# Start-up phase of a hand-synchronised macaron retention kernel: input load order, placement of two weight splits on the Pool queue, and PE warm-up matmuls

A Trainium2 kernel in raw Bass, reviewed for correctness before it was run.

## The reference

~~~python
import numpy as np
import jax
import jax.numpy as jnp
def _softmax(x, axis=-1):
    return jax.nn.softmax(x, axis=axis)
def _gelu(x):
    return jax.nn.gelu(x, approximate=True)
def _silu(x):
    return jax.nn.silu(x)
def _sigmoid(x):
    return jax.nn.sigmoid(x)
def _layernorm(x, axis=-1, eps=1e-05):
    m = jnp.mean(x, axis=axis, keepdims=True)
    v = jnp.var(x, axis=axis, keepdims=True)
    return (x - m) / jnp.sqrt(v + eps)
def _scatter_add(tgt, idx, src, axis=0):
    return tgt.at[idx].add(src)
def _segment_sum(src, seg, n):
    return jax.ops.segment_sum(src, seg, n)
kernel_name = 'mk_macaron_d1_jaxref_r4_d825e9'
def setup_inputs(seed: int=0):
    np.random.seed(seed)
    _w = jnp.asarray
    def _L0_attn_setup():
        import jax, jax.numpy as jnp
        import numpy as np
        NUM_HEADS = 8
        CHUNK = 64
        def _retention(q, k, v):
            B, Hn, L, DK = q.shape
            DV = v.shape[-1]
            C = CHUNK
            N = L // C
            dt = q.dtype
            gamma = (1.0 - jnp.exp2(-5.0 - jnp.arange(Hn, dtype=jnp.float32))).astype(dt)
            q = q * DK ** (-0.5)
            idx = jnp.arange(C)
            diff = idx[:, None] - idx[None, :]
            D = jnp.where(diff >= 0, gamma[:, None, None] ** diff, 0.0).astype(dt)
            decay_q = (gamma[:, None] ** (idx[None, :] + 1)).astype(dt)
            decay_k = (gamma[:, None] ** (C - 1 - idx[None, :])).astype(dt)
            decay_s = (gamma ** C).astype(dt)
            def to_chunks(x):
                return jnp.moveaxis(x.reshape(B, Hn, N, C, -1), 2, 0)
            qs, ks, vs = map(to_chunks, (q, k, v))
            def step(S, x):
                qc, kc, vc = x
                attn = jnp.einsum('bhid,bhjd->bhij', qc, kc) * D
                o_intra = jnp.einsum('bhij,bhje->bhie', attn, vc)
                o_inter = jnp.einsum('bhid,bhde->bhie', qc * decay_q[None, :, :, None], S)
                S_new = decay_s[None, :, None, None] * S + jnp.einsum('bhjd,bhje->bhde', kc * decay_k[None, :, :, None], vc)
                return (S_new, o_intra + o_inter)
            S0 = jnp.zeros((B, Hn, DK, DV), dt)
            _, o = jax.lax.scan(step, S0, (qs, ks, vs))
            return jnp.moveaxis(o, 0, 2).reshape(B, Hn, L, DV)
        def _xavier(key, fan_in, fan_out, gain=2 ** (-2.5)):
            limit = gain * np.sqrt(6.0 / (fan_in + fan_out))
            return jax.random.uniform(key, (fan_in, fan_out), jnp.float32, -limit, limit)
        key = jax.random.key(seed)
        k0, k1, k2, k3, k4 = jax.random.split(key, 5)
        B, L, D = (2, 1024, 256)
        return {'hidden_states': jax.random.normal(k0, (B, L, D), jnp.float32), 'rel_pos': jnp.zeros((1,), jnp.float32), 'Wq': _xavier(k1, D, D), 'Wk': _xavier(k2, D, D), 'Wv': _xavier(k3, D, D), 'Wo': _xavier(k4, D, D)}
    _L0_attn_in = _L0_attn_setup()
    def _L0_ffn_setup():
        import jax, jax.numpy as jnp
        import numpy as np
        DIM = 256
        def _reference_tuple_inner(x, W_r, W_k, W_v, mu_r, mu_k):
            B, T, C = x.shape
            x_prev = jnp.concatenate([jnp.zeros((B, 1, C), x.dtype), x[:, :-1, :]], axis=1)
            xr = mu_r * x + (1.0 - mu_r) * x_prev
            xk = mu_k * x + (1.0 - mu_k) * x_prev
            r = jax.nn.sigmoid(jnp.einsum('btc,dc->btd', xr, W_r))
            k = jnp.einsum('btc,dc->btd', xk, W_k)
            k_act = jnp.square(jax.nn.relu(k))
            out = r * jnp.einsum('btc,dc->btd', k_act, W_v)
            new_state = x[:, -1, :]
            return (out, new_state)
        key = jax.random.key(seed)
        ks = jax.random.split(key, 6)
        B, T, C = (8, 512, DIM)
        x = jax.random.normal(ks[0], (B, T, C), dtype=jnp.float32)
        s = 1.0 / np.sqrt(C)
        W_r = jax.random.uniform(ks[1], (C, C), jnp.float32, -s, s)
        W_k = jax.random.uniform(ks[2], (C, C), jnp.float32, -s, s)
        W_v = jax.random.uniform(ks[3], (C, C), jnp.float32, -s, s)
        mu_r = jax.random.uniform(ks[4], (C,), jnp.float32)
        mu_k = jax.random.uniform(ks[5], (C,), jnp.float32)
        return {'x': x, 'W_r': W_r, 'W_k': W_k, 'W_v': W_v, 'mu_r': mu_r, 'mu_k': mu_k}
    _L0_ffn_in = _L0_ffn_setup()
    _d = {'L0_attn_hidden_states': _L0_attn_in['hidden_states'], 'L0_attn_rel_pos': _L0_attn_in['rel_pos'], 'L0_attn_Wq': _L0_attn_in['Wq'], 'L0_attn_Wk': _L0_attn_in['Wk'], 'L0_attn_Wv': _L0_attn_in['Wv'], 'L0_attn_Wo': _L0_attn_in['Wo'], 'L0_ffn_W_r': _L0_ffn_in['W_r'], 'L0_ffn_W_k': _L0_ffn_in['W_k'], 'L0_ffn_W_v': _L0_ffn_in['W_v'], 'L0_ffn_mu_r': _L0_ffn_in['mu_r'], 'L0_ffn_mu_k': _L0_ffn_in['mu_k']}
    _x0 = _d['L0_attn_hidden_states']
    _d['L0_attn_hidden_states'] = jax.random.normal(jax.random.fold_in(jax.random.key(seed), 1), (1, 4096, 256), dtype=_x0.dtype)
    del _x0
    return _d
def reference(L0_attn_hidden_states, L0_attn_rel_pos, L0_attn_Wq, L0_attn_Wk, L0_attn_Wv, L0_attn_Wo, L0_ffn_W_r, L0_ffn_W_k, L0_ffn_W_v, L0_ffn_mu_r, L0_ffn_mu_k):
    def _L0_attn_ref(hidden_states, rel_pos, Wq, Wk, Wv, Wo):
        import jax, jax.numpy as jnp
        import numpy as np
        NUM_HEADS = 8
        CHUNK = 64
        def _retention(q, k, v):
            B, Hn, L, DK = q.shape
            DV = v.shape[-1]
            C = CHUNK
            N = L // C
            dt = q.dtype
            gamma = (1.0 - jnp.exp2(-5.0 - jnp.arange(Hn, dtype=jnp.float32))).astype(dt)
            q = q * DK ** (-0.5)
            idx = jnp.arange(C)
            diff = idx[:, None] - idx[None, :]
            D = jnp.where(diff >= 0, gamma[:, None, None] ** diff, 0.0).astype(dt)
            decay_q = (gamma[:, None] ** (idx[None, :] + 1)).astype(dt)
            decay_k = (gamma[:, None] ** (C - 1 - idx[None, :])).astype(dt)
            decay_s = (gamma ** C).astype(dt)
            def to_chunks(x):
                return jnp.moveaxis(x.reshape(B, Hn, N, C, -1), 2, 0)
            qs, ks, vs = map(to_chunks, (q, k, v))
            def step(S, x):
                qc, kc, vc = x
                attn = jnp.einsum('bhid,bhjd->bhij', qc, kc) * D
                o_intra = jnp.einsum('bhij,bhje->bhie', attn, vc)
                o_inter = jnp.einsum('bhid,bhde->bhie', qc * decay_q[None, :, :, None], S)
                S_new = decay_s[None, :, None, None] * S + jnp.einsum('bhjd,bhje->bhde', kc * decay_k[None, :, :, None], vc)
                return (S_new, o_intra + o_inter)
            S0 = jnp.zeros((B, Hn, DK, DV), dt)
            _, o = jax.lax.scan(step, S0, (qs, ks, vs))
            return jnp.moveaxis(o, 0, 2).reshape(B, Hn, L, DV)
        def _xavier(key, fan_in, fan_out, gain=2 ** (-2.5)):
            limit = gain * np.sqrt(6.0 / (fan_in + fan_out))
            return jax.random.uniform(key, (fan_in, fan_out), jnp.float32, -limit, limit)
        B, L, Dm = hidden_states.shape
        Hd = Dm // NUM_HEADS
        q = (hidden_states @ Wq).reshape(B, L, NUM_HEADS, Hd).transpose(0, 2, 1, 3)
        k = (hidden_states @ Wk).reshape(B, L, NUM_HEADS, Hd).transpose(0, 2, 1, 3)
        v = (hidden_states @ Wv).reshape(B, L, NUM_HEADS, Hd).transpose(0, 2, 1, 3)
        o = _retention(q, k, v)
        o = o.transpose(0, 2, 1, 3).reshape(B, L, Dm)
        return o @ Wo
    def _L0_ffn_ref(x, W_r, W_k, W_v, mu_r, mu_k):
        import jax, jax.numpy as jnp
        import numpy as np
        DIM = 256
        def _reference_tuple_inner(x, W_r, W_k, W_v, mu_r, mu_k):
            B, T, C = x.shape
            x_prev = jnp.concatenate([jnp.zeros((B, 1, C), x.dtype), x[:, :-1, :]], axis=1)
            xr = mu_r * x + (1.0 - mu_r) * x_prev
            xk = mu_k * x + (1.0 - mu_k) * x_prev
            r = jax.nn.sigmoid(jnp.einsum('btc,dc->btd', xr, W_r))
            k = jnp.einsum('btc,dc->btd', xk, W_k)
            k_act = jnp.square(jax.nn.relu(k))
            out = r * jnp.einsum('btc,dc->btd', k_act, W_v)
            new_state = x[:, -1, :]
            return (out, new_state)
        return _reference_tuple_inner(x, W_r, W_k, W_v, mu_r, mu_k)[0]
    x = L0_attn_hidden_states
    x = x + 0.5 * _L0_ffn_ref(_layernorm(x, axis=-1), L0_ffn_W_r, L0_ffn_W_k, L0_ffn_W_v, L0_ffn_mu_r, L0_ffn_mu_k)
    x = x + _L0_attn_ref(_layernorm(x, axis=-1), L0_attn_rel_pos, L0_attn_Wq, L0_attn_Wk, L0_attn_Wv, L0_attn_Wo)
    x = x + 0.5 * _L0_ffn_ref(_layernorm(x, axis=-1), L0_ffn_W_r, L0_ffn_W_k, L0_ffn_W_v, L0_ffn_mu_r, L0_ffn_mu_k)
    return x
_drawn_inputs = setup_inputs
def setup_inputs(seed=0):
    import zlib
    import numpy as np
    out = dict(_drawn_inputs(seed))
    spreads = {}
    factors = {'L0_ffn_W_r': 3.173, 'L0_ffn_mu_r': 6.381}
    for name, (base, spread) in spreads.items():
        noise = np.random.default_rng([zlib.crc32(name.encode()), seed]).standard_normal(out[name].shape)
        drawn = base * np.exp(spread * noise) if base else spread * noise
        out[name] = jnp.asarray(drawn.astype(out[name].dtype))
    for name, factor in factors.items():
        out[name] = (out[name] * factor).astype(out[name].dtype)
    return out
~~~

## The kernel before

This version passed the check below.

~~~python
from contextlib import ExitStack
import numpy as np
import concourse.bass as bass
from concourse import mybir
F32 = mybir.dt.float32
F32R = mybir.dt.float32r
ALU = mybir.AluOpType
ACT = mybir.ActivationFunctionType
P = 128
D = 256
G = D // P
TILES = 2
BT = TILES * P
HEADS = 8
HD = D // HEADS
HG = P // HD
EPS = 1e-5
FFN1, RET, FFN2 = 0, 1, 2
def build(nc, x_in, weights, mu_in, ident_in, decay_in, decq_in, deck_in, gstate_in, mask_in, x_out):
    tokens = x_in.shape[0]
    NB = tokens // BT
    x_blocks = x_in.rearrange("(n t p) c -> n p t c", t=TILES, p=P)
    out_blocks = x_out.rearrange("(n t p) c -> n p t c", t=TILES, p=P)
    with ExitStack() as ctx:
        def sb(name, shape, dt=F32):
            return ctx.enter_context(nc.sbuf_tensor(name, [P] + shape, dt))
        def ring(name, count, shape, dt=F32):
            return [sb(f"{name}_{k}", shape, dt) for k in range(count)]
        def sem(name):
            return ctx.enter_context(nc.semaphore(name))
        def sem3(name):
            return [sem(f"{name}_{s}") for s in ("ffn1", "ret", "ffn2")]
        W_R, W_K, W_V, W_Q, W_KEY, W_VAL, W_O = range(7)
        w_f32 = [sb(f"w_f32_{w}", [G, D]) for w in range(7)]
        w_hi = [sb(f"w_hi_{w}", [G, D], F32R) for w in range(7)]
        w_lo = [sb(f"w_lo_{w}", [G, D], F32R) for w in range(7)]
        mu = sb("mu", [2, G])
        ident = sb("ident", [P])
        decay = sb("decay", [HG, G, P])
        decq = sb("decq", [G, BT])
        deck = sb("deck", [BT // P, D])
        gstate = sb("gstate", [G, HD])
        mask = sb("mask", [G, HG, HD])
        exponent = sb("exponent", [TILES])
        eps = sb("eps", [TILES])
        minus_one = sb("minus_one", [TILES])
        x0 = ring("x0", 4, [TILES, D])
        x1 = ring("x1", 2, [TILES, D])
        x2 = ring("x2", 2, [TILES, D])
        y = ring("y", 2, [TILES, D])
        stats = [ring(f"stats_{s}", 2, [TILES, 6]) for s in range(3)]
        moments = [ring(f"moments_{s}", 2, [TILES, 2]) for s in range(3)]
        var_eps = [ring(f"var_eps_{s}", 2, [TILES]) for s in range(3)]
        minus_mean = [ring(f"minus_mean_{s}", 2, [TILES]) for s in range(3)]
        rstd = [ring(f"rstd_{s}", 2, [TILES]) for s in range(3)]
        shift = [ring(f"shift_{s}", 2, [TILES]) for s in range(3)]
        xn = [ring(f"xn_{s}", 2, [TILES, D]) for s in range(3)]
        def ffn(name, count, shape, dt=F32):
            return {f: ring(f"{name}_{f}", count, shape, dt) for f in (FFN1, FFN2)}
        xnT = ffn("xnT", 2, [G, BT + 1])
        dT = ffn("dT", 2, [G, BT])
        xkT, xrT = ffn("xkT", 2, [G, BT]), ffn("xrT", 2, [G, BT])
        xk_hi, xk_lo = ffn("xk_hi", 2, [G, BT], F32R), ffn("xk_lo", 2, [G, BT], F32R)
        xr_hi, xr_lo = ffn("xr_hi", 2, [G, BT], F32R), ffn("xr_lo", 2, [G, BT], F32R)
        reluT, sqT = ffn("reluT", 1, [G, BT]), ffn("sqT", 1, [G, BT])
        ka_hi, ka_lo = ffn("ka_hi", 1, [G, BT], F32R), ffn("ka_lo", 1, [G, BT], F32R)
        rgate, gatedx = ffn("rgate", 1, [TILES, D]), ffn("gatedx", 1, [TILES, D])
        xa_hi, xa_lo = sb("xa_hi", [G, BT], F32R), sb("xa_lo", [G, BT], F32R)
        qT, kT = sb("qT", [G, BT]), sb("kT", [G, BT])
        vrow, krow = sb("vrow", [TILES, D]), sb("krow", [TILES, D])
        attn = [sb(f"attn_{r}", [G, TILES, P]) for r in range(HG)]
        state = [sb(f"state_{c}", [G, HD]) for c in range(TILES)]
        state_dec = [sb(f"state_dec_{c}", [G, HD]) for c in range(TILES)]
        state_bd = [sb(f"state_bd_{c}", [G, HG, HD]) for c in range(TILES)]
        o_hi, o_lo = sb("o_hi", [G, BT], F32R), sb("o_lo", [G, BT], F32R)
        bank = [ctx.enter_context(nc.psum_tensor(f"bank{b}", [P, 512], F32)) for b in range(8)]
        def halves(b):
            return bank[b][:].rearrange("p (g t) -> p g t", g=2)
        B_T = {FFN1: 2, RET: 3, FFN2: 5}
        B_HID, B_GATE, B_OUT = {FFN1: 3, FFN2: 5}, {FFN1: 6, FFN2: 6}, {FFN1: 0, FFN2: 5}
        B_Q, B_KEY, B_VAL, B_KROW = 7, 3, 0, 3
        B_SCORES = (1, 7, 4, 2)
        B_OT, B_U, B_Y = 2, (0, 7), 2
        w_loaded = [sem(f"w_loaded{w}") for w in range(7)]
        ident_loaded, mu_loaded = sem("ident_loaded"), sem("mu_loaded")
        tables_loaded = sem("tables_loaded")
        w_hi_ready = [sem(f"w_hi_ready{w}") for w in range(7)]
        w_lo_ready = [sem(f"w_lo_ready{w}") for w in range(7)]
        halo_zeroed, state_zeroed = sem("halo_zeroed"), sem("state_zeroed")
        constants_set = sem("constants_set")
        x0_loaded = [sem(f"x0_loaded{k}") for k in range(len(x0))]
        y_stored = [sem(f"y_stored{k}") for k in range(len(y))]
        stats_ready, moments_ready = sem3("stats_ready"), sem3("moments_ready")
        var_ready, minus_mean_ready = sem3("var_ready"), sem3("minus_mean_ready")
        rstd_ready, shift_ready = sem3("rstd_ready"), sem3("shift_ready")
        xn_ready = sem3("xn_ready")
        xnT_psum = sem3("xnT_psum")
        halo_ready, xnT_ready = sem3("halo_ready"), sem3("xnT_ready")
        d_ready = sem3("d_ready")
        xk_ready, xr_ready = sem3("xk_ready"), sem3("xr_ready")
        xk_hi_ready, xr_hi_ready = sem3("xk_hi_ready"), sem3("xr_hi_ready")
        xk_lo_ready, xr_lo_ready = sem3("xk_lo_ready"), sem3("xr_lo_ready")
        hid_psum, gate_psum, out_psum = sem3("hid_psum"), sem3("gate_psum"), sem3("out_psum")
        relu_ready, gate_ready = sem3("relu_ready"), sem3("gate_ready")
        sq_ready = sem3("sq_ready")
        ka_hi_ready, ka_lo_ready = sem3("ka_hi_ready"), sem3("ka_lo_ready")
        gated = sem3("gated")
        xout_ready = sem3("xout_ready")
        xa_hi_ready, xa_lo_ready = sem("xa_hi_ready"), sem("xa_lo_ready")
        q_psum, key_psum, val_psum, krow_psum = sem("q_psum"), sem("key_psum"), sem("val_psum"), sem("krow_psum")
        q_ready, key_ready, val_ready, krow_ready = sem("q_ready"), sem("key_ready"), sem("val_ready"), sem("krow_ready")
        scores_psum = sem("scores_psum")
        attn_ready = [sem(f"attn_ready{r}") for r in range(HG)]
        inter_done = [sem(f"inter_done{c}") for c in range(TILES)]
        intra_done = sem("intra_done")
        u_psum = [sem(f"u_psum{c}") for c in range(TILES)]
        state_scaled = [sem(f"state_scaled{c}") for c in range(TILES)]
        state_ready = [sem(f"state_ready{c}") for c in range(TILES)]
        state_bd_ready = [sem(f"state_bd_ready{c}") for c in range(TILES)]
        o_hi_ready, o_lo_ready = sem("o_hi_ready"), sem("o_lo_ready")
        y_psum = sem("y_psum")
        def outside(n):
            return not 0 <= n < NB
        def split(engine, w):
            engine.wait_ge(w_loaded[w], 16)
            engine.tensor_copy(w_hi[w][:], w_f32[w][:]).then_inc(w_hi_ready[w], 1)
            engine.wait_ge(w_hi_ready[w], 1)
            engine.tensor_tensor(w_lo[w][:], w_f32[w][:], w_hi[w][:].bitcast(F32), ALU.subtract).then_inc(w_lo_ready[w], 1)
        block = ctx.enter_context(nc.Block())
        @block.sync
        def _(sp):
            def load_x(n):
                if outside(n):
                    return
                sp.wait_ge(xout_ready[FFN1], max(n - len(x0) + 1, 0))
                sp.dma_start(x0[n % len(x0)][:], x_blocks[n]).then_inc(x0_loaded[n % len(x0)], 16)
            def load_w(w):
                sp.dma_start(w_f32[w][:], weights[w].rearrange("(g p) d -> p g d", g=G)).then_inc(w_loaded[w], 16)
            def store_y(n):
                if outside(n):
                    return
                sp.wait_ge(xout_ready[FFN2], n + 1)
                sp.dma_start(out_blocks[n], y[n % 2][:]).then_inc(y_stored[n % 2], 16)
            load_x(0)
            load_w(W_K)
            load_w(W_R)
            load_w(W_V)
            load_x(1)
            for w in (W_Q, W_KEY, W_VAL, W_O):
                load_w(w)
            for table, source in ((decq, decq_in), (deck, deck_in), (gstate, gstate_in), (mask, mask_in), (decay, decay_in)):
                sp.dma_start(table[:], source).then_inc(tables_loaded, 16)
            for n in range(2, len(x0)):
                load_x(n)
            for n in range(NB + 4):
                load_x(n + len(x0))
                store_y(n - 4)
            for k in range(len(y)):
                sp.wait_ge(y_stored[k], 16 * NB // 2)
        @block.gpsimd
        def _(pool):
            def inverse_std(s, n):
                if outside(n):
                    return
                m = moments[s][n % 2]
                pool.wait_ge(moments_ready[s], 2 * n + 2)
                pool.tensor_tensor(var_eps[s][n % 2][:], m[:, :, 1], eps[:], ALU.add).then_inc(var_ready[s], 1)
                pool.tensor_tensor(minus_mean[s][n % 2][:], m[:, :, 0], minus_one[:], ALU.mult).then_inc(minus_mean_ready[s], 1)
                pool.wait_ge(xn_ready[s], max(2 * (n - 1), 0))
                pool.wait_ge(var_ready[s], n + 1)
                pool.tensor_tensor(rstd[s][n % 2][:], var_eps[s][n % 2][:], exponent[:], ALU.pow).then_inc(rstd_ready[s], 1)
                pool.wait_ge(rstd_ready[s], n + 1)
                pool.wait_ge(minus_mean_ready[s], n + 1)
                pool.tensor_tensor(shift[s][n % 2][:], minus_mean[s][n % 2][:], rstd[s][n % 2][:], ALU.mult).then_inc(shift_ready[s], 1)
            def xr_low(f, n):
                if outside(n):
                    return
                pool.wait_ge(xr_hi_ready[f], n + 1)
                pool.tensor_tensor(xr_lo[f][n % 2][:], xrT[f][n % 2][:], xr_hi[f][n % 2][:].bitcast(F32),
                                   ALU.subtract).then_inc(xr_lo_ready[f], 1)
            def spread_state(c, n):
                if outside(n):
                    return
                pool.wait_ge(state_ready[c], n + 1)
                pool.wait_ge(inter_done[1 - c], n + c)
                pool.tensor_tensor(state_bd[1 - c][:], state[c][:].unsqueeze(2).broadcast_to([P, G, HG, HD]),
                                   mask[:], ALU.mult).then_inc(state_bd_ready[1 - c], 1)
            def add_ffn2(n):
                if outside(n):
                    return
                pool.wait_ge(gated[FFN2], n + 1)
                pool.wait_ge(y_stored[n % 2], 16 * (n // 2))
                pool.tensor_tensor(y[n % 2][:], x2[n % 2][:], gatedx[FFN2][0][:], ALU.add).then_inc(xout_ready[FFN2], 1)
            pool.memset(exponent[:], -0.5).then_inc(constants_set, 1)
            pool.memset(eps[:], EPS).then_inc(constants_set, 1)
            pool.memset(minus_one[:], -1.0).then_inc(constants_set, 1)
            for f in (FFN1, FFN2):
                pool.memset(xnT[f][0][:, :, 0:1], 0.0).then_inc(halo_zeroed, 1)
            pool.memset(state[1][:], 0.0).then_inc(state_zeroed, 1)
            pool.memset(state_bd[0][:], 0.0).then_inc(state_zeroed, 1)
            pool.wait_ge(constants_set, 3)
            def one_round(i):
                inverse_std(FFN1, i)
                if i == 0:
                    split(pool, W_V)
                    split(pool, W_Q)
                    split(pool, W_KEY)
                add_ffn2(i - 6)
                xr_low(FFN2, i - 5)
                inverse_std(FFN2, i - 4)
                spread_state(1, i - 4)
                xr_low(FFN1, i - 1)
                inverse_std(RET, i - 2)
                spread_state(0, i - 3)
            for i in range(NB + 6):
                one_round(i)
        @block.scalar
        def _(act):
            def normalize(s, n, x):
                if outside(n):
                    return
                act.wait_ge(shift_ready[s], n + 1)
                act.wait_ge(xnT_psum[s], max(n - 1, 0))
                for t in range(TILES):
                    act.activation(xn[s][n % 2][:, t, :], x[n % len(x)][:, t, :], ACT.Identity, bias=shift[s][n % 2][:, t:t + 1],
                                   scale=rstd[s][n % 2][:, t:t + 1]).then_inc(xn_ready[s], 1)
            def evacuate_T(f, n):
                if outside(n):
                    return
                act.wait_ge(xnT_psum[f], n + 1)
                act.wait_ge(xk_ready[f], max(2 * (n - 1), 0))
                act.wait_ge(xr_ready[f], max(2 * (n - 1), 0))
                act.activation(xnT[f][n % 2][:, :, 1:BT + 1], halves(B_T[f]), ACT.Copy).then_inc(xnT_ready[f], 1)
                if n > 0:
                    act.wait_ge(xnT_ready[f], n)
                    act.activation(xnT[f][n % 2][:, :, 0:1], xnT[f][(n - 1) % 2][:, :, BT:BT + 1], ACT.Copy).then_inc(halo_ready[f], 1)
            def xk_high(f, n):
                if outside(n):
                    return
                act.wait_ge(xk_ready[f], 2 * n + 2)
                act.wait_ge(hid_psum[f], max(n - 1, 0))
                act.activation(xk_hi[f][n % 2][:], xkT[f][n % 2][:], ACT.Copy).then_inc(xk_hi_ready[f], 1)
            def xr_high(f, n):
                if outside(n):
                    return
                act.wait_ge(xr_ready[f], 2 * n + 2)
                act.wait_ge(gate_psum[f], max(n - 1, 0))
                act.activation(xr_hi[f][n % 2][:], xrT[f][n % 2][:], ACT.Copy).then_inc(xr_hi_ready[f], 1)
            def relu(f, n):
                if outside(n):
                    return
                act.wait_ge(hid_psum[f], n + 1)
                act.activation(reluT[f][0][:], halves(B_HID[f]), ACT.Relu).then_inc(relu_ready[f], 1)
            def square(f, n):
                if outside(n):
                    return
                act.wait_ge(relu_ready[f], n + 1)
                act.wait_ge(ka_lo_ready[f], n)
                act.activation(sqT[f][0][:], reluT[f][0][:], ACT.Square).then_inc(sq_ready[f], 1)
            def square_high(f, n):
                if outside(n):
                    return
                act.wait_ge(relu_ready[f], n + 1)
                act.wait_ge(out_psum[f], n)
                act.activation(ka_hi[f][0][:], reluT[f][0][:], ACT.Square).then_inc(ka_hi_ready[f], 1)
            def sigmoid(f, n):
                if outside(n):
                    return
                act.wait_ge(gate_psum[f], n + 1)
                act.wait_ge(gated[f], n)
                act.activation(rgate[f][0][:], halves(B_GATE[f]), ACT.Sigmoid).then_inc(gate_ready[f], 1)
            def xa_high(n):
                if outside(n):
                    return
                act.wait_ge(xnT_psum[RET], n + 1)
                act.wait_ge(val_psum, n)
                act.activation(xa_hi[:], halves(B_T[RET]), ACT.Copy).then_inc(xa_hi_ready, 1)
            def evacuate_key(n):
                if outside(n):
                    return
                act.wait_ge(key_psum, n + 1)
                act.wait_ge(scores_psum, HG * n)
                act.activation(kT[:], halves(B_KEY), ACT.Copy).then_inc(key_ready, 1)
            def evacuate_value(n):
                if outside(n):
                    return
                act.wait_ge(val_psum, n + 1)
                act.wait_ge(u_psum[1], n)
                act.activation(vrow[:], halves(B_VAL), ACT.Copy).then_inc(val_ready, 1)
            def o_high(n):
                if outside(n):
                    return
                act.wait_ge(inter_done[1], n + 1)
                act.wait_ge(y_psum, n)
                act.activation(o_hi[:], halves(B_OT), ACT.Copy).then_inc(o_hi_ready, 1)
            act.dma_start(ident[:], ident_in).then_inc(ident_loaded, 16)
            act.dma_start(mu[:], mu_in).then_inc(mu_loaded, 16)
            act.preload_act_table(ACT.Sigmoid)
            def one_round(i):
                normalize(FFN1, i, x0)
                xk_high(FFN1, i - 1)
                sigmoid(FFN1, i - 2)
                xr_high(FFN2, i - 5)
                relu(FFN2, i - 5)
                square_high(FFN2, i - 5)
                evacuate_key(i - 3)
                evacuate_T(FFN1, i)
                square(FFN2, i - 5)
                normalize(FFN2, i - 4, x2)
                xr_high(FFN1, i - 1)
                evacuate_T(FFN2, i - 4)
                evacuate_value(i - 3)
                sigmoid(FFN2, i - 5)
                relu(FFN1, i - 1)
                xk_high(FFN2, i - 4)
                square_high(FFN1, i - 1)
                square(FFN1, i - 1)
                normalize(RET, i - 2, x1)
                o_high(i - 3)
                xa_high(i - 2)
            for i in range(NB + 5):
                one_round(i)
        @block.vector
        def _(dve):
            def layer_stats(s, n, x):
                if outside(n):
                    return
                if s == FFN1:
                    dve.wait_ge(x0_loaded[n % len(x0)], 16 * (n // len(x0) + 1))
                else:
                    dve.wait_ge(xout_ready[s - 1], n + 1)
                for t in range(TILES):
                    dve.bn_stats(stats[s][n % 2][:, t, :], x[n % len(x)][:, t, :]).then_inc(stats_ready[s], 1)
                dve.wait_ge(shift_ready[s], max(n - 1, 0))
                dve.wait_ge(stats_ready[s], 2 * n + 2)
                for t in range(TILES):
                    dve.bn_aggr(moments[s][n % 2][:, t, :], stats[s][n % 2][:, t, :]).then_inc(moments_ready[s], 1)
            def difference(f, n):
                if outside(n):
                    return
                if n == 0:
                    dve.wait_ge(halo_zeroed, 2)
                dve.wait_ge(xnT_ready[f], n + 1)
                dve.wait_ge(halo_ready[f], n)
                dve.tensor_tensor(dT[f][n % 2][:], xnT[f][n % 2][:, :, 1:BT + 1], xnT[f][n % 2][:, :, 0:BT],
                                  ALU.subtract).then_inc(d_ready[f], 1)
            def mix_k(f, n):
                if outside(n):
                    return
                if n == 0:
                    dve.wait_ge(mu_loaded, 16)
                dve.wait_ge(d_ready[f], n + 1)
                dve.wait_ge(xk_lo_ready[f], max(n - 1, 0))
                for g in range(G):
                    dve.scalar_tensor_tensor(out=xkT[f][n % 2][:, g, :], in0=dT[f][n % 2][:, g, :], scalar=mu[:, 1, g:g + 1],
                                             in1=xnT[f][n % 2][:, g, 0:BT], op0=ALU.mult, op1=ALU.add).then_inc(xk_ready[f], 1)
            def mix_r(f, n):
                if outside(n):
                    return
                dve.wait_ge(d_ready[f], n + 1)
                dve.wait_ge(xr_lo_ready[f], max(n - 1, 0))
                for g in range(G):
                    dve.scalar_tensor_tensor(out=xrT[f][n % 2][:, g, :], in0=dT[f][n % 2][:, g, :], scalar=mu[:, 0, g:g + 1],
                                             in1=xnT[f][n % 2][:, g, 0:BT], op0=ALU.mult, op1=ALU.add).then_inc(xr_ready[f], 1)
            def xk_low(f, n):
                if outside(n):
                    return
                dve.wait_ge(xk_hi_ready[f], n + 1)
                dve.tensor_tensor(xk_lo[f][n % 2][:], xkT[f][n % 2][:], xk_hi[f][n % 2][:].bitcast(F32),
                                  ALU.subtract).then_inc(xk_lo_ready[f], 1)
            def square_low(f, n):
                if outside(n):
                    return
                dve.wait_ge(sq_ready[f], n + 1)
                dve.wait_ge(ka_hi_ready[f], n + 1)
                dve.tensor_tensor(ka_lo[f][0][:], sqT[f][0][:], ka_hi[f][0][:].bitcast(F32), ALU.subtract).then_inc(ka_lo_ready[f], 1)
            def gate(f, n):
                if outside(n):
                    return
                dve.wait_ge(out_psum[f], n + 1)
                dve.wait_ge(gate_ready[f], n + 1)
                if f == FFN2:
                    dve.wait_ge(xout_ready[FFN2], n)
                dve.scalar_tensor_tensor(out=gatedx[f][0][:], in0=halves(B_OUT[f]), scalar=0.5, in1=rgate[f][0][:],
                                         op0=ALU.mult, op1=ALU.mult).then_inc(gated[f], 1)
            def add_ffn1(n):
                if outside(n):
                    return
                dve.wait_ge(gated[FFN1], n + 1)
                dve.tensor_tensor(x1[n % 2][:], x0[n % len(x0)][:], gatedx[FFN1][0][:], ALU.add).then_inc(xout_ready[FFN1], 1)
            def xa_low(n):
                if outside(n):
                    return
                dve.wait_ge(xa_hi_ready, n + 1)
                dve.tensor_tensor(xa_lo[:], halves(B_T[RET]), xa_hi[:].bitcast(F32), ALU.subtract).then_inc(xa_lo_ready, 1)
            def decayed_query(n):
                if outside(n):
                    return
                if n == 0:
                    dve.wait_ge(tables_loaded, 16 * 5)
                dve.wait_ge(q_psum, n + 1)
                dve.wait_ge(inter_done[1], n)
                dve.tensor_tensor(qT[:], halves(B_Q), decq[:], ALU.mult).then_inc(q_ready, 1)
            def decayed_key(n):
                if outside(n):
                    return
                dve.wait_ge(krow_psum, n + 1)
                dve.wait_ge(u_psum[1], n)
                dve.tensor_tensor(krow[:], halves(B_KROW), deck[:], ALU.mult).then_inc(krow_ready, 1)
            def mask_scores(r, n):
                if outside(n):
                    return
                dve.wait_ge(scores_psum, HG * n + r + 1)
                dve.wait_ge(intra_done, n)
                dve.tensor_tensor(attn[r][:], bank[B_SCORES[r]][:].rearrange("p (g c i) -> p g c i", g=G, c=TILES),
                                  decay[:, r, :, :].unsqueeze(2).broadcast_to([P, G, TILES, P]), ALU.mult).then_inc(attn_ready[r], 1)
            def scale_state(c, n):
                if outside(n):
                    return
                if n == 0 and c == 0:
                    dve.wait_ge(state_zeroed, 2)
                dve.wait_ge(state_ready[1 - c], n + c)
                dve.tensor_tensor(state_dec[c][:], state[1 - c][:], gstate[:], ALU.mult).then_inc(state_scaled[c], 1)
            def update_state(c, n):
                if outside(n):
                    return
                dve.wait_ge(u_psum[c], n + 1)
                dve.wait_ge(state_scaled[c], n + 1)
                dve.wait_ge(state_bd_ready[1 - c], n)
                dve.tensor_tensor(state[c][:], bank[B_U[c]][:, 0:G * HD].rearrange("p (g e) -> p g e", g=G), state_dec[c][:],
                                  ALU.add).then_inc(state_ready[c], 1)
            def o_low(n):
                if outside(n):
                    return
                dve.wait_ge(o_hi_ready, n + 1)
                dve.tensor_tensor(o_lo[:], halves(B_OT), o_hi[:].bitcast(F32), ALU.subtract).then_inc(o_lo_ready, 1)
            def add_retention(n):
                if outside(n):
                    return
                dve.wait_ge(y_psum, n + 1)
                dve.wait_ge(xout_ready[FFN2], max(n - 1, 0))
                dve.tensor_tensor(x2[n % 2][:], halves(B_Y), x1[n % 2][:], ALU.add).then_inc(xout_ready[RET], 1)
            def one_round(i):
                layer_stats(FFN1, i, x0)
                if i == 0:
                    split(dve, W_K)
                    split(dve, W_R)
                gate(FFN2, i - 6)
                xk_low(FFN2, i - 5)
                difference(FFN1, i - 1)
                scale_state(1, i - 4)
                square_low(FFN1, i - 2)
                mix_k(FFN1, i - 1)
                o_low(i - 4)
                update_state(1, i - 4)
                scale_state(0, i - 3)
                mix_r(FFN1, i - 1)
                xa_low(i - 3)
                mix_r(FFN2, i - 5)
                xk_low(FFN1, i - 1)
                if i == 1:
                    split(dve, W_VAL)
                    split(dve, W_O)
                add_retention(i - 4)
                gate(FFN1, i - 2)
                layer_stats(FFN2, i - 4, x2)
                add_ffn1(i - 2)
                decayed_query(i - 3)
                layer_stats(RET, i - 2, x1)
                decayed_key(i - 3)
                square_low(FFN2, i - 5)
                mask_scores(3, i - 3)
                mask_scores(0, i - 3)
                mask_scores(2, i - 3)
                difference(FFN2, i - 4)
                mask_scores(1, i - 3)
                mix_k(FFN2, i - 4)
                update_state(0, i - 3)
            for i in range(NB + 6):
                one_round(i)
        @block.tensor
        def _(pe):
            def freed(n, *holders):
                if outside(n):
                    return
                for read, m in holders:
                    if not outside(m):
                        pe.wait_ge(read, m + 1)
                        return
            def transpose_T(s, n):
                if outside(n):
                    return
                if s == FFN1 and n == 0:
                    pe.wait_ge(ident_loaded, 16)
                pe.wait_ge(xn_ready[s], 2 * n + 2)
                for g in range(G):
                    for t in range(TILES):
                        mm = pe.transpose(halves(B_T[s])[:, g, t * P:(t + 1) * P], xn[s][n % 2][:, t, g * P:(g + 1) * P], ident[:])
                mm.then_inc(xnT_psum[s], 1)
            def half_T(b, w, hi, lo, m):
                cols = slice(m * P, (m + 1) * P)
                passes = [(w_hi[w], hi), (w_lo[w], hi), (w_hi[w], lo)]
                for j, (g, (wt, xt)) in enumerate([(g, p) for g in range(G) for p in passes]):
                    mm = pe.matmul(halves(b)[:, m, :], wt[:, g, cols], xt[:, g, :], start=(j == 0), stop=(j == 5))
                return mm
            def half_rows(b, w, hi, lo, t):
                cols = slice(t * P, (t + 1) * P)
                passes = [(hi, w_hi[w]), (hi, w_lo[w]), (lo, w_hi[w])]
                for j, (g, (xt, wt)) in enumerate([(g, p) for g in range(G) for p in passes]):
                    mm = pe.matmul(halves(b)[:, t, :], xt[:, g, cols], wt[:, g, :], start=(j == 0), stop=(j == 5))
                return mm
            def weight_split(n, w):
                if n == 0:
                    pe.wait_ge(w_hi_ready[w], 1)
                    pe.wait_ge(w_lo_ready[w], 1)
            def hidden(f, n, half):
                if outside(n):
                    return
                if half == 0:
                    pe.wait_ge(xk_lo_ready[f], n + 1)
                    weight_split(n, W_K)
                mm = half_T(B_HID[f], W_K, xk_hi[f][n % 2], xk_lo[f][n % 2], half)
                if half == 1:
                    mm.then_inc(hid_psum[f], 1)
            def gate(f, n, half):
                if outside(n):
                    return
                if half == 0:
                    pe.wait_ge(xr_lo_ready[f], n + 1)
                    weight_split(n, W_R)
                mm = half_rows(B_GATE[f], W_R, xr_hi[f][n % 2], xr_lo[f][n % 2], half)
                if half == 1:
                    mm.then_inc(gate_psum[f], 1)
            def ffn_out(f, n, half):
                if outside(n):
                    return
                if half == 0:
                    pe.wait_ge(ka_lo_ready[f], n + 1)
                    weight_split(n, W_V)
                mm = half_rows(B_OUT[f], W_V, ka_hi[f][0], ka_lo[f][0], half)
                if half == 1:
                    mm.then_inc(out_psum[f], 1)
            def query(n, half):
                if outside(n):
                    return
                if half == 0:
                    pe.wait_ge(xa_lo_ready, n + 1)
                    weight_split(n, W_Q)
                mm = half_T(B_Q, W_Q, xa_hi, xa_lo, half)
                if half == 1:
                    mm.then_inc(q_psum, 1)
            def key(n, half):
                if outside(n):
                    return
                if half == 0:
                    pe.wait_ge(xa_lo_ready, n + 1)
                    weight_split(n, W_KEY)
                mm = half_T(B_KEY, W_KEY, xa_hi, xa_lo, half)
                if half == 1:
                    mm.then_inc(key_psum, 1)
            def value(n, half):
                if outside(n):
                    return
                if half == 0:
                    pe.wait_ge(xa_lo_ready, n + 1)
                    weight_split(n, W_VAL)
                mm = half_rows(B_VAL, W_VAL, xa_hi, xa_lo, half)
                if half == 1:
                    mm.then_inc(val_psum, 1)
            def key_rows(n):
                if outside(n):
                    return
                pe.wait_ge(key_ready, n + 1)
                for c in range(TILES):
                    for g in range(G):
                        mm = pe.transpose(halves(B_KROW)[:, c, g * P:(g + 1) * P], kT[:, g, c * P:(c + 1) * P], ident[:])
                mm.then_inc(krow_psum, 1)
            def scores(n, group, last):
                if outside(n):
                    return
                g, c = group // TILES, group % TILES
                pe.wait_ge(q_ready, n + 1)
                pe.wait_ge(key_ready, n + 1)
                for r in range(HG):
                    rows = slice(r * HD, (r + 1) * HD)
                    mm = pe.matmul(bank[B_SCORES[r]][:, group * P:(group + 1) * P], kT[rows, g, c * P:(c + 1) * P],
                                   qT[rows, g, c * P:(c + 1) * P], start=True, stop=True)
                    if last:
                        mm.then_inc(scores_psum, 1)
            def inter(c, n):
                if outside(n):
                    return
                if c == 0:
                    pe.wait_ge(q_ready, n + 1)
                    pe.wait_ge(state_bd_ready[0], n)
                    if n == 0:
                        pe.wait_ge(state_zeroed, 2)
                else:
                    pe.wait_ge(state_bd_ready[1], n + 1)
                for g in range(G):
                    mm = pe.matmul(halves(B_OT)[:, g, c * P:(c + 1) * P], state_bd[c][:, g, :, :].rearrange("p h e -> p (h e)"),
                                   qT[:, g, c * P:(c + 1) * P], start=(c == 0 and g == 0), stop=(c == 1),
                                   skip_group_check=True)
                mm.then_inc(inter_done[c], 1)
            def intra(n):
                if outside(n):
                    return
                pe.wait_ge(val_ready, n + 1)
                for c in range(TILES):
                    for g in range(G):
                        for r in range(HG):
                            if c == 0 and g == 0:
                                pe.wait_ge(attn_ready[r], n + 1)
                            cols = slice(g * P + r * HD, g * P + (r + 1) * HD)
                            mm = pe.matmul(halves(B_OT)[r * HD:(r + 1) * HD, g, c * P:(c + 1) * P], vrow[:, c, cols],
                                           attn[r][:, g, c, :], start=False, stop=(c == 0), skip_group_check=True)
                mm.then_inc(intra_done, 1)
            def outer(c, n):
                if outside(n):
                    return
                pe.wait_ge(krow_ready, n + 1)
                pe.wait_ge(val_ready, n + 1)
                for g in range(G):
                    for r in range(HG):
                        cols = slice(g * P + r * HD, g * P + (r + 1) * HD)
                        mm = pe.matmul(bank[B_U[c]][r * HD:(r + 1) * HD, g * HD:(g + 1) * HD], krow[:, c, cols],
                                       vrow[:, c, cols], start=True, stop=True, skip_group_check=True)
                mm.then_inc(u_psum[c], 1)
            def retention_out(n, half):
                if outside(n):
                    return
                if half == 0:
                    pe.wait_ge(o_lo_ready, n + 1)
                    weight_split(n, W_O)
                mm = half_rows(B_Y, W_O, o_hi, o_lo, half)
                if half == 1:
                    mm.then_inc(y_psum, 1)
            def keep_warm(b, count):
                for _ in range(count):
                    pe.matmul(bank[b][:, 0:D], w_hi[W_K][:, 0, 0:P], w_hi[W_K][:, 0, :], start=True, stop=True)
            def one_round(i):
                freed(i, (xout_ready[RET], i - 4), (o_lo_ready, i - 4), (attn_ready[3], i - 4), (xnT_ready[FFN1], i - 1))
                transpose_T(FFN1, i)
                query(i - 3, 1)
                freed(i - 5, (gate_ready[FFN1], i - 2), (gate_ready[FFN2], i - 6))
                gate(FFN2, i - 5, 0)
                freed(i - 3, (gated[FFN1], i - 2), (state_ready[0], i - 4), (val_ready, i - 4))
                value(i - 3, 0)
                freed(i - 3, (key_ready, i - 3), (xa_lo_ready, i - 3), (relu_ready[FFN1], i - 2), (krow_ready, i - 4))
                key_rows(i - 3)
                freed(i - 3, (attn_ready[0], i - 4))
                freed(i - 3, (q_ready, i - 3), (state_ready[1], i - 4), (attn_ready[1], i - 4))
                freed(i - 3, (attn_ready[2], i - 4))
                freed(i - 3, (xnT_ready[FFN1], i), (xout_ready[RET], i - 4), (o_lo_ready, i - 4), (attn_ready[3], i - 4))
                scores(i - 3, 0, False)
                scores(i - 3, 1, False)
                scores(i - 3, 3, False)
                scores(i - 3, 2, True)
                freed(i - 4, (relu_ready[FFN2], i - 5), (gated[FFN2], i - 6), (xnT_ready[FFN2], i - 5))
                transpose_T(FFN2, i - 4)
                value(i - 3, 1)
                gate(FFN2, i - 5, 1)
                freed(i - 1, (krow_ready, i - 3), (key_ready, i - 3), (xa_lo_ready, i - 3), (relu_ready[FFN1], i - 2))
                hidden(FFN1, i - 1, 0)
                freed(i - 3, (attn_ready[3], i - 3), (xnT_ready[FFN1], i), (xout_ready[RET], i - 4), (o_lo_ready, i - 4))
                inter(0, i - 3)
                freed(i - 5, (xnT_ready[FFN2], i - 4), (relu_ready[FFN2], i - 5), (gated[FFN2], i - 6))
                ffn_out(FFN2, i - 5, 0)
                freed(i - 3, (val_ready, i - 3), (gated[FFN1], i - 2), (state_ready[0], i - 4))
                outer(0, i - 3)
                hidden(FFN1, i - 1, 1)
                ffn_out(FFN2, i - 5, 1)
                freed(i - 1, (gate_ready[FFN2], i - 5), (gate_ready[FFN1], i - 2))
                gate(FFN1, i - 1, 0)
                intra(i - 3)
                freed(i - 3, (attn_ready[1], i - 3), (q_ready, i - 3), (state_ready[1], i - 4))
                outer(1, i - 3)
                inter(1, i - 3)
                gate(FFN1, i - 1, 1)
                freed(i - 4, (gated[FFN2], i - 5), (xnT_ready[FFN2], i - 4), (relu_ready[FFN2], i - 5))
                hidden(FFN2, i - 4, 0)
                freed(i - 2, (relu_ready[FFN1], i - 1), (krow_ready, i - 3), (key_ready, i - 3), (xa_lo_ready, i - 3))
                transpose_T(RET, i - 2)
                hidden(FFN2, i - 4, 1)
                freed(i - 1, (state_ready[0], i - 3), (val_ready, i - 3), (gated[FFN1], i - 2))
                ffn_out(FFN1, i - 1, 0)
                freed(i - 3, (o_lo_ready, i - 3), (attn_ready[3], i - 3), (xnT_ready[FFN1], i), (xout_ready[RET], i - 4))
                retention_out(i - 3, 0)
                ffn_out(FFN1, i - 1, 1)
                retention_out(i - 3, 1)
                freed(i - 2, (xa_lo_ready, i - 2), (relu_ready[FFN1], i - 1), (krow_ready, i - 3), (key_ready, i - 3))
                key(i - 2, 0)
                freed(i - 2, (state_ready[1], i - 3), (attn_ready[1], i - 3), (q_ready, i - 3))
                query(i - 2, 0)
                key(i - 2, 1)
            for i in range(NB + 5):
                one_round(i)
def tables():
    gamma = (1.0 - 2.0 ** (-5.0 - np.arange(HEADS))).astype(np.float64)
    head = np.arange(HEADS).reshape(G, HG)
    i = np.arange(P)
    diff = i[None, :] - i[:, None]
    lower = (diff >= 0) * gamma[:, None, None] ** (P - 1 - i)[:, None]
    decay = np.stack([np.stack([lower[head[g, r]] for g in range(G)], 1) for r in range(HG)], 1)
    by_partition = np.repeat(head.T, HD, 0)
    decq = np.tile(gamma[by_partition][:, :, None] ** (i + 1 - P), (1, 1, TILES)) * HD ** -0.5
    by_column = np.repeat(np.arange(HEADS), HD)
    deck = np.repeat((gamma[by_column][None, :] ** (P - 1 - i)[:, None])[:, None, :], TILES, 1)
    gstate = np.repeat((gamma[by_partition] ** P)[:, :, None], HD, 2)
    own = (np.arange(P)[:, None, None] // HD == np.arange(HG)[None, :, None]) * np.ones((1, 1, HD))
    mask = own[:, None, :, :] * gstate[:, :, None, :]
    return [np.ascontiguousarray(t, dtype=np.float32) for t in (np.eye(P), decay, decq, deck, gstate, mask)]
def kernel(L0_attn_hidden_states, L0_attn_rel_pos, L0_attn_Wq, L0_attn_Wk, L0_attn_Wv, L0_attn_Wo,
           L0_ffn_W_r, L0_ffn_W_k, L0_ffn_W_v, L0_ffn_mu_r, L0_ffn_mu_k):
    import concourse.bacc as bacc
    from concourse.bass_utils import run_bass_kernel_spmd
    shape = L0_attn_hidden_states.shape
    x = np.ascontiguousarray(L0_attn_hidden_states).reshape(-1, D)
    weights = [np.ascontiguousarray(w) for w in (np.asarray(L0_ffn_W_r).T, np.asarray(L0_ffn_W_k).T, np.asarray(L0_ffn_W_v).T,
                                                 L0_attn_Wq, L0_attn_Wk, L0_attn_Wv, L0_attn_Wo)]
    mu = np.stack([np.asarray(L0_ffn_mu_r).reshape(G, P), np.asarray(L0_ffn_mu_k).reshape(G, P)])
    mu = np.ascontiguousarray(mu.transpose(2, 0, 1))
    arrays = {"x": x, "mu": mu}
    arrays.update({f"w{n}": w for n, w in enumerate(weights)})
    arrays.update(dict(zip(("ident", "decay", "decq", "deck", "gstate", "mask"), tables())))
    nc = bacc.Bacc("TRN2", target_bir_lowering=False, num_devices=1)
    aps = {n: nc.dram_tensor(f"in_{n}", a.shape, mybir.dt.from_np(a.dtype), kind="ExternalInput").ap() for n, a in arrays.items()}
    out = nc.dram_tensor("x_out", x.shape, F32, kind="ExternalOutput").ap()
    build(nc, aps["x"], [aps[f"w{n}"] for n in range(7)], aps["mu"], aps["ident"], aps["decay"], aps["decq"],
          aps["deck"], aps["gstate"], aps["mask"], out)
    r = run_bass_kernel_spmd(nc, [{f"in_{n}": a for n, a in arrays.items()}], core_ids=[0])
    return np.asarray(r.results[0]["x_out"]).reshape(shape)
~~~

## The change

The change reworks the first two rounds of the pipeline so that the steady state is reached sooner. Blocks of `x` are loaded between the FFN weights, so the early layer norms do not queue behind all the weights. The Pool engine defers the hi/lo splits of `W_Q` and `W_KEY` to round 1, since retention needs them only from round 2. The tensor engine runs short bursts of discarded matmuls on the already split `W_K` in rounds 0 and 1, so that its clock is up when the real projections arrive.

~~~diff
--- before.py
+++ after.py
@@ -142,17 +142,17 @@
                 sp.wait_ge(xout_ready[FFN2], n + 1)
                 sp.dma_start(out_blocks[n], y[n % 2][:]).then_inc(y_stored[n % 2], 16)
             load_x(0)
             load_w(W_K)
+            load_x(1)
             load_w(W_R)
+            load_x(2)
             load_w(W_V)
-            load_x(1)
+            load_x(3)
             for w in (W_Q, W_KEY, W_VAL, W_O):
                 load_w(w)
             for table, source in ((decq, decq_in), (deck, deck_in), (gstate, gstate_in), (mask, mask_in), (decay, decay_in)):
                 sp.dma_start(table[:], source).then_inc(tables_loaded, 16)
-            for n in range(2, len(x0)):
-                load_x(n)
             for n in range(NB + 4):
                 load_x(n + len(x0))
                 store_y(n - 4)
             for k in range(len(y)):
@@ -202,15 +202,16 @@
             def one_round(i):
                 inverse_std(FFN1, i)
                 if i == 0:
                     split(pool, W_V)
-                    split(pool, W_Q)
-                    split(pool, W_KEY)
                 add_ffn2(i - 6)
                 xr_low(FFN2, i - 5)
                 inverse_std(FFN2, i - 4)
                 spread_state(1, i - 4)
                 xr_low(FFN1, i - 1)
+                if i == 1:
+                    split(pool, W_Q)
+                    split(pool, W_KEY)
                 inverse_std(RET, i - 2)
                 spread_state(0, i - 3)
             for i in range(NB + 6):
                 one_round(i)
@@ -640,8 +641,13 @@
                     pe.matmul(bank[b][:, 0:D], w_hi[W_K][:, 0, 0:P], w_hi[W_K][:, 0, :], start=True, stop=True)
             def one_round(i):
                 freed(i, (xout_ready[RET], i - 4), (o_lo_ready, i - 4), (attn_ready[3], i - 4), (xnT_ready[FFN1], i - 1))
                 transpose_T(FFN1, i)
+                if i == 0:
+                    pe.wait_ge(w_hi_ready[W_K], 1)
+                    keep_warm(B_Q, 8)
+                if i == 1:
+                    keep_warm(B_Q, 10)
                 query(i - 3, 1)
                 freed(i - 5, (gate_ready[FFN1], i - 2), (gate_ready[FFN2], i - 6))
                 gate(FFN2, i - 5, 0)
                 freed(i - 3, (gated[FFN1], i - 2), (state_ready[0], i - 4), (val_ready, i - 4))
~~~

## The check

The check is the build for the chip, then a run in the instruction-level simulator with its race detector on. The run must end, and the outputs must be finite and agree with the reference within bounds. The ways it can end:

A. it passes
B. a data race: two accesses to the same memory (SBUF, PSUM or DRAM) that nothing orders, a PSUM bank conflict among them
C. a semaphore race: a wait that different increments can meet, or an increment or clear that is not ordered with a wait and can change what the wait sees
D. deadlock or hang: instructions wait on each other for ever, whether the build finds the cycle, the simulator stops, or the run times out
E. NaN or inf turns up in an output or on the way
F. wrong values: finite, but they differ from the reference by more than the check allows
G. a read of memory that was never written or still holds another tile's data, or an access out of bounds
H. the build refuses the kernel: no space, an operand or instruction that the hardware rules do not allow, or a check of the builder such as low-precision accumulation
I. the chip stops the program with an error

## The review, before the run

The PE warm-up is the only new memory traffic, so it comes first.

**Bank 7 (`B_Q`, `B_SCORES[1]`, `B_U[1]`).** `keep_warm(B_Q, 8)` and `keep_warm(B_Q, 10)` write columns 0:256 in rounds 0 and 1.
- In those rounds `query(i - 3, 1)`, `query(i - 2, 0)`, `scores(i - 3, ...)` and `outer(1, i - 3)` are all `outside`. The first real writer is `query(0, 0)` in round 2, on the same engine.
- The first reader is `decayed_query(0)`, behind `dve.wait_ge(q_psum, n + 1)`. `q_psum` is raised by the last matmul of `query(0, 1)` in round 3, after every warm-up matmul in PE order.
- No other engine touches bank 7 before that, so there is no bank conflict. The `freed` call before `query(0, 0)` has only out-of-range holders, and none is needed, because the warm-up result has no reader.

**Repeated PE writes to one region.** The 18 matmuls overwrite the same columns with no semaphore between them. The Trainium skill's PSUM page says matmuls complete in issue order. The passing version already relies on this: the six matmuls of `half_T` hit one region and only the last one increments.

**Accumulation state.** Each warm-up matmul has `start=True, stop=True`, so no group stays open. `query(0, 0)` opens with `start=(j == 0)`, which overwrites and cannot inherit a warm-up value.

**Operand of the warm-up.** `w_hi[W_K]` is written once, by `split(dve, W_K)` in DVE round 0. PE waits `pe.wait_ge(w_hi_ready[W_K], 1)` before the first read, and round 1 follows in the same queue. Nothing rewrites the tensor.
- Shapes: stationary [128,128], moving [128,256], output [128,256] fp32, which is half a bank.
- Both operands are F32R, produced by `tensor_copy` into an F32R tile, as for `hidden`.

**Deadlock from the new PE wait.** DVE reaches `split(dve, W_K)` after `layer_stats(FFN1, 0)`. That needs `x0_loaded[0]` ≥ 16, `shift_ready` ≥ 0 and its own `stats_ready` ≥ 2; the split then needs `w_loaded[W_K]`. None of these depends on PE. `transpose_T(FFN1, 0)` has already been issued, so ACT can evacuate it.

**Moved splits.** `split(pool, W_Q)` and `split(pool, W_KEY)` now follow `xr_low(FFN1, 0)` in round 1. That call waits on `xr_hi_ready[FFN1]` ≥ 1, reached through transpose 0, the evacuation, `mix_r` and `xr_high`; none needs W_Q or W_KEY.
- Their readers are `key(0, 0)` and `query(0, 0)` in PE round 2. Both go through `weight_split(0, w)`, which waits on hi and lo separately.
- PE in rounds 0 and 1 needs only W_K, W_R and W_V. W_V is still split by Pool in round 0, and `ffn_out(FFN1, 0, 0)` waits for it.
- Each split runs once, since `i == 1` occurs once. No other wait relied on the old Pool position: the memsets and `halo_zeroed`/`state_zeroed` come before the rounds.

**DMA order.** `load_x(1..3)` wait for `max(n - 3, 0)` = 0, so SP never blocks between weights. The removed loop loaded exactly blocks 2 and 3; the steady loop still begins at block 4. Each block is loaded once, and slot k reaches 16·4 over 16 blocks. `layer_stats` waits `16 * (n // len(x0) + 1)` on its own slot, so arrival order does not matter. `tables_loaded` still gets five increments before the wait for 80.

**Uninitialised reads and numerics.** Warm-up values reach no output. All other arithmetic is unchanged.

The least trusted place is the unsemaphored overwrite in `keep_warm`, if the race detector treated PE writes with `start=True` more strictly than accumulating ones. Nothing in the passing code suggests that.

Chances: A 95%, B 2%, C 0.5%, D 1%, E 0.2%, F 0.4%, G 0.3%, H 0.5%, I 0.1%.

Forecast: A

## The result

The version failed with a data race.

~~~text
RaceCondition: Single-core race (core 0)
READ(gstate) without proper synchronization with prior op WRITE(gstate) that updates tables_loaded to 48, but this READ only waited on tables_loaded >= 0. The prior op is SDMA packets on HWDGE queue of SP (qSPDynamicHW) engines 0,1,2,3,4,5,6,7,8,9,10,11,12,13,14,15 (#13 on engine 0).
Prior Instruction I-69 :  SP DMACopy out=[dt.float32@gstate_set:[[64, 128], [1, 64]]] in=[dt.float32@in_gstate_set:[[64, 128], [1, 64]]] queue=qSPDynamicHW mode=Copy oob_is_err=True cce_op=AluOpType.bypass single_packet=False ant_dge_precooked=True  update:S[tables_loaded]+=16
Current Instruction I-2014 : DVE TensorTensor wait:S[state_ready1]>=0 out=[dt.float32@state_dec_0_set:[[64, 128], [1, 64]]] in=[dt.float32@state_1_set:[[64, 128], [1, 64]], dt.float32@gstate_set:[[64, 128], [1, 64]]] op=AluOpType.mult  update:S[state_scaled0]++1
~~~

## The repair

A later version passed the same check. Against the failing version:

~~~diff
--- before.py
+++ after.py
@@ -420,6 +420,7 @@
                     return
                 if n == 0 and c == 0:
                     dve.wait_ge(state_zeroed, 2)
+                    dve.wait_ge(tables_loaded, 16 * 5)
                 dve.wait_ge(state_ready[1 - c], n + c)
                 dve.tensor_tensor(state_dec[c][:], state[1 - c][:], gstate[:], ALU.mult).then_inc(state_scaled[c], 1)
             def update_state(c, n):
~~~

## Why

**The fault.** `scale_state(c, n)` on DVE reads `gstate` as an operand, but its only waits concern the state:

`if n == 0 and c == 0: dve.wait_ge(state_zeroed, 2)`
`dve.wait_ge(state_ready[1 - c], n + c)`

The only DVE wait for the tables is in `decayed_query`, `dve.wait_ge(tables_loaded, 16 * 5)` at `n == 0`. In the DVE round, `scale_state(0, i - 3)` stands before `decayed_query(i - 3)`. In round 3, the first round where both run, `gstate` is therefore read before any wait on `tables_loaded`.

**The message.** The tables load in the order `decq`, `deck`, `gstate`, `mask`, `decay`, each adding 16. `gstate` takes the count to 48, the value in the message. The reader writes `state_dec_0` and waits on `state_ready1` ≥ 0. With `c = 0` that value is `n + c = 0`, so it is `scale_state(0, 0)` in round 3. DVE's last known value of `tables_loaded` there is 0, as the message says.

**Why the earlier version passed.** The same unguarded read was there, but `load_x(2)` and `load_x(3)` were issued on the SP queue after the five tables. DVE waited for `x0_loaded[2]` in `layer_stats(FFN1, 2)` and for `x0_loaded[3]` in `layer_stats(FFN1, 3)`, both before `scale_state(0, 0)`. Each covers 128 partitions, so by the Trainium skill's "DMA: Bandwidth & Descriptors" it spreads over 16 engines, as the message shows for `gstate`. That page says a semaphore increment lands only after every earlier write of its engine. A full 16 on a later block therefore implied that `gstate` had landed.

**What the change removed.** `load_x(1)`, `load_x(2)` and `load_x(3)` now come before `W_V` or directly after it, and all weights come before the tables. The next SP load after the tables is `load_x(4)`, which DVE first waits for in round 4. Every SP load that DVE knows to be complete at that read was queued ahead of `gstate`, and nothing orders the two loads on the ACT queue, `ident` and `mu`, after it, so the implied edge is gone.

**Other tables.** `decq`, `deck` and `decay` are read on DVE after the wait in `decayed_query(0)`. `mask` is read by `spread_state(0, 0)` on Pool behind `state_ready[0]` ≥ 1, which `update_state(0, 0)` raises at the end of DVE round 3, also after that wait. Only the first `gstate` read was exposed.

**The repair.** It adds `dve.wait_ge(tables_loaded, 16 * 5)` to the `n == 0 and c == 0` branch, ahead of the read. This is a real ordering edge. DVE runs in order, so it covers all later table reads on that engine. The value 80 is right: five loads share one semaphore, and 48 would not show which of them had landed. It cannot deadlock, because the table loads sit behind no unmet wait on SP.

The warm-up matmuls and the moved Pool splits have nothing to do with the fault; the passing version keeps them, and the new load order too. Issuing one of blocks 2 and 3 after the tables again would restore the implied edge (not run), but would leave the read dependent on queue order.

**Not settled.** No run prints how the detector models queue order; that the later `x` loads supplied the edge is inferred from the code, the passing version and the skill page. The report also does not say whether the bytes had landed at the moment of the read.

## On a chip

The missing order is real on a chip: by the skill's DMA page only a full completion count shows that data has landed, and none that covers `gstate` is waited for before that read. The damage would be narrow, since this trip multiplies `gstate` by `state[1]`, which was set to 0.0: stale finite bytes should still give zero, while stale NaN or infinity patterns would put NaN into the state and every later block. Whether the load would ever be that late is not run.

## The review in hindsight

The review missed the fault in the paragraph on DMA order. It wrote "`layer_stats` waits `16 * (n // len(x0) + 1)` on its own slot, so arrival order does not matter." and "`tables_loaded` still gets five increments before the wait for 80."

The first statement is true for the `x0` tiles, but was taken to hold for everything on the SP queue. It assumed that no other reader drew its ordering from those waits. The second checks the count of increments against one wait, without asking whether that wait precedes every reader of the tables.

The code would have shown it. Listing the readers of the five tables gives `scale_state` for `gstate`, with no wait on `tables_loaded` in its body. The DVE round places `scale_state(0, i - 3)` above `decayed_query(i - 3)`. The only remaining source of order was a later DMA on the same queue, and the diff moves ahead of the tables the only two loads behind them that DVE waited for before the read, blocks 2 and 3.

The review's least trusted place, the repeated overwrite in `keep_warm`, was sound: the repaired version keeps it and passes. Its analysis of bank 7 and of the moved splits also stands.

## What to carry to other kernels

When a change reorders DMA issues on a queue, look beyond the moved transfers' own waits. A wait on a later transfer may be the only thing that orders an earlier one, and moving it ahead removes that edge without touching the reader. For every buffer loaded on the queue, list its readers and check that each has, earlier on its own engine or through a chain of semaphores, a wait for the full count of that buffer's load. A single wait guarding several tables must stand before the first reader in the engine's program order.
